# A change to a kernel

A Trainium2 kernel in raw Bass. Each change is traced through the code before it is run; then its result is given, and at the end why.

## The inputs

From the reference program:

~~~python
kernel_name = 'mk_gnn_preln_d4_gnn_r64_4ec2b2'
~~~

The reference program's inputs, by name, type and shape:

~~~text
x: float32 [100000, 32]
src: int32 [25000]
dst: int32 [25000]
edge_attr_16: float32 [25000, 16]
edge_attr_3: float32 [25000, 3]
L0_gnn_mu: float32 [32, 3]
L0_gnn_sigma: float32 [32, 3]
L0_gnn_W: float32 [32, 32]
L0_gnn_b: float32 [32]
L1_gnn_W1: float32 [64, 32, 32]
L1_gnn_R1: float32 [32, 32]
L1_gnn_b1: float32 [32]
L1_gnn_g1: float32 [32]
L1_gnn_be1: float32 [32]
L1_gnn_W2: float32 [64, 32, 32]
L1_gnn_R2: float32 [32, 32]
L1_gnn_b2: float32 [32]
L1_gnn_g2: float32 [32]
L1_gnn_be2: float32 [32]
L1_gnn_W3: float32 [64, 32, 32]
L1_gnn_R3: float32 [32, 32]
L1_gnn_b3: float32 [32]
L1_gnn_g3: float32 [32]
L1_gnn_be3: float32 [32]
L3_gnn_w1a: float32 [48, 96]
L3_gnn_b1a: float32 [96]
L3_gnn_w1b: float32 [96, 96]
L3_gnn_b1b: float32 [96]
L3_gnn_w2a: float32 [128, 48]
L3_gnn_b2a: float32 [48]
L3_gnn_w2b: float32 [48, 32]
L3_gnn_b2b: float32 [32]
~~~

## The kernel

This version passes the check below. Parts that the changes do not touch are left out, as marked.

~~~python
from contextlib import ExitStack
import concourse.bass as bass
from concourse import mybir
F32, BF16, I32 = mybir.dt.float32, mybir.dt.bfloat16, mybir.dt.int32
ACT, ALU, AX = mybir.ActivationFunctionType, mybir.AluOpType, mybir.AxisListType
N, F, E = 100000, 32, 25000
P, Q = 128, 4
BLOCKS = 50
EC = BLOCKS * P
EP = Q * EC
ROWS = EP // P
HR = ROWS // 2
# ... lines 13 to 58 left out
def staged(e, *stages):
    most = max(lag for lag, _ in stages)
    start = (most + 5) // 2 * 2
    def single(n):
        for lag, step in stages:
            i = n - lag
            if 0 <= i < BLOCKS:
                step(i, i % 2, i // 2 + 1)
    for n in range(start):
        single(n)
    with e.Fori(start // 2 + 1, BLOCKS // 2 + 1) as r:
        for odd in (0, 1):
            for lag, step in stages:
                k = (odd - lag) % 2
                j = r if odd - lag == k else r - (k + lag - odd) // 2
                step(2 * j - 2 + k, k, j)
    for n in range(BLOCKS, BLOCKS + most):
        single(n)
def ln_centre(pe, s, n, t, i, g, banks=1):
    after(pe, s["x" + n], i + 1)
    after(pe, s["h" + n], i + 1 - banks)
    pe.matmul(t["cen"], g["centre"], t["x"], start=True, stop=True).then_inc(s["cen" + n], 1)
def ln_square(act, s, n, t, i):
    after(act, s["cen" + n], i + 1)
    act.activation(t["sq"], t["cen"], ACT.Square).then_inc(s["sq" + n], 1)
def ln_mean(pe, s, n, t, i, g):
    after(pe, s["sq" + n], i + 1)
    pe.matmul(t["var"], g["mean"], t["sq"], start=True, stop=True).then_inc(s["var" + n], 1)
def ln_root(act, s, n, t, i, g):
    after(act, s["var" + n], i + 1)
    act.activation(t["sd"], t["var"], ACT.Sqrt, bias=g["V"]["eps"]).then_inc(s["sd" + n], 1)
# ... lines 90 to 390 left out
def degrees(nc, g):
    a, sb, psum, MSG, ident = g["a"], g["sb"], g["psum"], g["MSG"], g["ident"]
    scan_phase(nc, g, "cnt", [MSG])
    with ExitStack() as c:
        s = sems(c, nc, "deg", "fix eidx flat rows tr cnt pairs sd rd stg0 stg1 sent0 sent1")
# ... lines 396 to 402 left out
        def _(e):
# ... lines 404 to 408 left out
            for h in range(2):
                e.dma_start(cr[:, h, :], g["cntflat"][h * HR * P:(h + 1) * HR * P].rearrange("(r c) -> r c", c=P)).then_inc(s["rows"], 16)
# ... lines 411 to 415 left out
        def _(e):
            e.wait_ge(s["rows"], 32)
# ... lines 418 to 449 left out
def layer0(nc, g):
    a, V, BD, sb, psum, ident = g["a"], g["V"], g["BD"], g["sb"], g["psum"], g["ident"]
    with ExitStack() as c:
# ... lines 453 to 457 left out
        before = sb(c, "before", [P, P])
# ... lines 459 to 515 left out
        def _(e):
# ... lines 517 to 536 left out
            staged(e, (1, lambda i, k, j: ln_centre(e, s, "e", t, i, g)),
                   (2, weights),
                   (0, enter),
                   (1, lambda i, k, j: ln_mean(e, s, "e", t, i, g)),
                   (2, sums))
        @block.scalar
        def _(e):
# ... lines 544 to 565 left out
            staged(e, (1, lambda i, k, j: ln_square(e, s, "e", t, i)),
# ... lines 567 to 570 left out
                   (1, lambda i, k, j: ln_root(e, s, "e", t, i, g)),
                   (0, squares))
        @block.vector
        def _(e):
# ... lines 575 to 625 left out
            staged(e, (3, sums), (2, split), (2, shared), (2, last_part), (1, exponent), (1, messages))
def place(nc, g):
    V, sb, psum, ident, HS, HDW = g["V"], g["sb"], g["psum"], g["ident"], g["HS"], g["HDW"]
    with ExitStack() as c:
# ... lines 630 to 658 left out
        def _(e):
# ... lines 660 to 669 left out
            staged(e, (0, load), (2, store))
# ... lines 671 to 674 left out
        def _(e):
# ... lines 676 to 687 left out
            staged(e, (1, lambda i, k, j: ln_centre(e, s, "e", te(k), i, g, 2)),
                   (1, lambda i, k, j: ln_centre(e, s, "z", tz(k), i, g, 2)),
                   (0, dense),
                   (1, lambda i, k, j: ln_mean(e, s, "e", te(k), i, g)),
                   (0, edges),
                   (1, lambda i, k, j: ln_mean(e, s, "z", tz(k), i, g)))
        @block.scalar
        def _(e):
            def rows(i, k, j):
# ... lines 697 to 708 left out
            staged(e, (0, rows),
                   (1, lambda i, k, j: ln_square(e, s, "e", te(k), i)),
                   (1, lambda i, k, j: ln_square(e, s, "z", tz(k), i)),
                   (0, dense),
                   (1, lambda i, k, j: ln_root(e, s, "e", te(k), i, g)),
                   (0, edges),
                   (1, lambda i, k, j: ln_root(e, s, "z", tz(k), i, g)))
        @block.vector
        def _(e):
# ... lines 718 to 735 left out
            staged(e, (0, take), (0, pointers), (1, edges), (1, keep), (1, dense))
# ... lines 737 to 753 left out
def spline(nc, g, l):
    a, V, BD, sb, psum, ident = g["a"], g["V"], g["BD"], g["sb"], g["psum"], g["ident"]
    HS, MSG, basis = g["HS"], g["MSG"], g["basis"]
    with ExitStack() as c:
        s = sems(c, nc, f"sp{l}", "w " + GATHER + " yi0 yi1 yo0 yo1 ex ev lk ey hs hsd t1 t4 cf tt ttc y prod red m mw "
# ... lines 759 to 761 left out
        py = [psum(c, f"py{n}", [P, BANK]) for n in range(3)]
# ... lines 763 to 773 left out
        def _(e):
# ... lines 775 to 779 left out
            staged(e, *([(0, sources)] if l > 1 else []), (1, dense))
        @block.sync
        def _(e):
# ... lines 783 to 791 left out
            staged(e, (0, load), (1, store))
# ... lines 793 to 795 left out
        def _(e):
# ... lines 797 to 806 left out
            def rows(i, k, j):
                after(e, s["hs"], i + 1)
                after(e, s["t4"], i)
                e.transpose(pt[:, :], hs[:, :], ident).then_inc(s["t1"], 1)
# ... lines 811 to 823 left out
            def messages(i, k, j):
                after(e, s["red"], Q * (i + 1))
                after(e, s["mw"], i)
                e.transpose(pm[:, :], msg[:, :, :], ident).then_inc(s["m"], 1)
            tile = [(1, product(q)) for q in range(Q)]
            staged(e, tile[0], (2, messages), *([(0, sources)] if l > 1 else []), tile[1], tile[2], (0, rows), tile[3], (0, columns),
                   (0, dense))
        @block.scalar
        def _(e):
            def norm(i, k, j):
                after(e, s[f"yi{k}"], 16 * j)
                e.activation(yz[:, k], yz[:, k], ACT.Identity, bias=C, scale=A).then_inc(s["zh"], 1)
            def layer(i, k, j):
                after(e, s["ex"], i + 1)
                after(e, s["ey"], i)
                e.activation(v[:, :], px[:, :], ACT.Identity, bias=V[f"b{l - 1}"]).then_inc(s["ev"], 1)
            def states(i, k, j):
                after(e, s["ey"], i + 1)
                after(e, s["t1"], i)
                after(e, s["hsd"], i)
                e.activation(hs[:, :], lk[:, :], ACT.Identity, bias=C, scale=A).then_inc(s["hs"], 1)
            def columns(i, k, j):
                after(e, s["tt"], i + 1)
                after(e, s["y"], Q * (i - 1))
                e.copy(TT[:, k], ptt[:, :, :]).then_inc(s["ttc"], 1)
            def dense(i, k, j):
                after(e, s["zr"], i + 1)
                after(e, s["st"], i - 1)
                after(e, s[f"yo{k}"], 16 * (j - 1))
                e.activation(zv[:, k], pz[:, :], ACT.Identity, bias=V[f"b{l}"]).then_inc(s["zv"], 1)
            staged(e, *([(1, layer), (1, states)] if l > 1 else []), (1, columns), (0, norm), (1, dense))
        @block.vector
        def _(e):
            def layer(i, k, j):
                after(e, s["ev"], i + 1)
                after(e, s["hs"], i)
                e.scalar_tensor_tensor(lk[:, :], v[:, :], SLOPE, v[:, :], ALU.mult, ALU.max).then_inc(s["lk"], 1)
            def residual(i, k, j):
                after(e, s["lk"], i + 1)
                e.tensor_tensor(lk[:, :], lk[:, :], at(HS, i), ALU.add).then_inc(s["ey"], 1)
            def states(i, k, j):
                if l > 1:
                    after(e, s["hs"], i + 1)
                    copy(e, at(HS, i), hs[:, :]).then_inc(s["hsd"], 1)
                else:
                    after(e, s["t1"], i)
                    copy(e, hs[:, :], at(HS, i)).then_inc(s["hs"], 1)
            def factors(i, k, j):
                b0, b1 = (basis[:, d].rearrange("p (q b) k -> p q b k", q=Q)[:, :, bass.ds(i, 1)].rearrange("p q b k -> p (q b) k") for d in range(2))
                after(e, s["prod"], Q * (i - 1))
                e.tensor_tensor(cf[:, k], bc(b1, KS), bc_mid(b0, KS), ALU.mult).then_inc(s["cf"], 1)
            def spread(i, k, j):
                b2 = basis[:, 2].rearrange("p (q b) k -> p q b k", q=Q)[:, :, bass.ds(i, 1)].rearrange("p q b k -> p (q b) k")
                after(e, s["t1"], i + 1)
                after(e, s["tt"], i)
                e.tensor_tensor(T4[:, :, :, :], bc_mid(pt[:, :].rearrange("p (q f) -> p q f", q=Q), KS), bc(b2, F), ALU.mult).then_inc(s["t4"], 1)
            def leaky(i, k, j):
                after(e, s["zv"], i + 1)
                e.scalar_tensor_tensor(zv[:, k], zv[:, k], SLOPE, zv[:, k], ALU.mult, ALU.max).then_inc(s["zl"], 1)
            def statistics(i, k, j):
                after(e, s["zy"], i + 1)
                e.bn_stats(g["stats"][:, bass.ds(i, 1), :].rearrange("p b c -> p (b c)"), zv[:, k]).then_inc(s["st"], 1)
            def product(q):
                def step(i, k, j):
                    n = Q * i + q + 1
                    if q == 0:
                        after(e, s["cf"], i + 1)
                    after(e, s["y"], n)
                    after(e, s["red"], n - 2)
                    e.tensor_tensor(prod[:, q % 2], py[bank[q]][:, :].rearrange("p (k f) -> p k f", f=F),
                                    bc(cf[:, k, q].rearrange("p a b -> p (a b)"), F), ALU.mult).then_inc(s["prod"], 1)
                return step
            def reduction(q):
                def step(i, k, j):
                    if q == 0:
                        after(e, s["m"], i)
                    after(e, s["prod"], Q * i + q + 1)
                    e.tensor_reduce(msg[:, q, :], prod[:, q % 2].rearrange("p k f -> p f k"), AX.X, ALU.add).then_inc(s["red"], 1)
                return step
            def write(i, k, j):
                after(e, s["m"], i + 1)
# ... lines 905 to 912 stand in the diff
    V, BD, sb, psum, ident = g["V"], g["BD"], g["sb"], g["psum"], g["ident"]
    HDW, MSG, agg = g["HDW"], g["MSG"], g["agg"]
    with ExitStack() as c:
        s = sems(c, nc, f"re{l}", "mt t ag r0 r1 x v lk y ym st norm p q f n")
        pt, px, pg = psum(c, "pt", [P, 2, BANK]), psum(c, "px", [P, 2, BANK]), psum(c, "pg", [P, 2])
        mt, ag = sb(c, "mt", [P, 2, P]), sb(c, "ag", [P, 2, Q, F])
        v, ym = sb(c, "v", [P, 2, 2, P]), sb(c, "ym", [P, 2, 2, P])
        stats, sums = sb(c, "st2", [P, 2, BLOCKS, 6]), sb(c, "sums", [P, 2, 2])
        f = sb(c, "f", [P, 8])
        block = c.enter_context(nc.Block())
        def hdw(i):
            return HDW[:, bass.ds(i, 1)].rearrange("p b w c -> p (b w) c")
        @block.sync
        def _(e):
            def store(i, k, j):
                after(e, s["ag"], i + 1)
                e.dma_start(g["runs"][0:EP, :].rearrange("(q b p) f -> b p q f", q=Q, b=BLOCKS)[bass.ds(i, 1)].rearrange("b p q f -> (b p) q f"),
                            ag[:, k]).then_inc(s[f"r{k}"], 16)
            each_block(e, store)
            for k in range(2):
                e.wait_ge(s[f"r{k}"], 16 * (BLOCKS // 2))
        @block.tensor
        def _(e):
            def rows(i, k, j):
                after(e, s["mt"], i + 1)
                after(e, s["ag"], i - 1)
                e.transpose(pt[:, k, 0:P], mt[:, k, :], ident).then_inc(s["t"], 1)
            def states(i, k, j):
                after(e, s["ag"], i + 1)
                after(e, s["v"], i - 1)
                e.matmul(px[:, k, 0:2 * P], BD[f"R{l}"], hdw(i), start=True, stop=False, skip_group_check=True)
                e.matmul(px[:, k, 0:P], ag[:, k, :, :], ident, start=False, stop=True, skip_group_check=True).then_inc(s["x"], 1)
            staged(e, (0, rows), (1, states))
            e.wait_ge(s["f"], 1)
            e.matmul(pg[:, :], g["groups"], f[:, 0:2], start=True, stop=True).then_inc(s["p"], 1)
        @block.scalar
        def _(e):
            def body(i, k, j):
                after(e, s["x"], i + 1)
                after(e, s["y"], i - 1)
                e.activation(v[:, k].rearrange("p w c -> p (w c)"), px[:, k, 0:2 * P], ACT.Identity, bias=V[f"b{l}"]).then_inc(s["v"], 1)
            each_block(e, body)
            e.wait_ge(s["q"], 3)
            e.activation(f[:, 4:5], f[:, 4:5], ACT.Sqrt, bias=V["eps"]).then_inc(s["q"], 1)
        @block.gpsimd
        def _(e):
            def states(i, k, j):
                after(e, s["lk"] if l < 3 else s["v"], i + 1)
                e.tensor_tensor(hdw(i), v[:, k], hdw(i), ALU.add).then_inc(s["y"], 1)
            def ends(i, k, j):
                after(e, s["y"], i + 1)
                after(e, s["st"], 2 * (i - 1))
                e.tensor_tensor(ym[:, k], hdw(i), bc_first(at(g["last"], i), 2), ALU.mult).then_inc(s["ym"], 1)
            staged(e, (0, states), (1, ends))
        @block.vector
        def _(e):
            def carried(i, k, j):
                after(e, s["t"], i - 1)
                e.scalar_tensor_tensor(mt[:, k, :], at(g["first"], i), g["carry"][:, 0:1], at(MSG, i), ALU.mult, ALU.add).then_inc(s["mt"], 1)
            def means(i, k, j):
                after(e, s["t"], i + 1)
                after(e, s[f"r{k}"], 16 * (j - 1))
                after(e, s["x"], i - 1)
                e.tensor_tensor(ag[:, k], pt[:, k, 0:P].rearrange("p (q f) -> p q f", q=Q), bc(tiles(g["rcE"], i), F), ALU.mult).then_inc(s["ag"], 1)
            def leaky(i, k, j):
                after(e, s["v"], i + 1)
                e.scalar_tensor_tensor(v[:, k], v[:, k], SLOPE, v[:, k], ALU.mult, ALU.max).then_inc(s["lk"], 1)
            def statistics(i, k, j):
                after(e, s["ym"], i + 1)
                for w in range(2):
                    e.bn_stats(stats[:, w, bass.ds(i, 1), :].rearrange("p b c -> p (b c)"), ym[:, k, w, :]).then_inc(s["st"], 1)
            staged(e, *([(3, leaky)] if l < 3 else []), (1, means), (0, carried), (5, statistics))
            e.wait_ge(s["st"], 2 * BLOCKS)
            for w in range(2):
                e.bn_aggr(sums[:, w, :], stats[:, w].rearrange("p b (t c) -> p (b t) c", c=3)).then_inc(s["n"], 1)
            e.wait_ge(s["n"], 2)
            for w, (mean, var) in enumerate(((sums[:, 0, 0:1], sums[:, 0, 1:2]), (sums[:, 1, 0:1], sums[:, 1, 1:2]))):
                e.scalar_tensor_tensor(var, mean, mean, var, ALU.mult, ALU.add).then_inc(s["n"], 1)
            e.wait_ge(s["n"], 4)
            e.tensor_tensor(f[:, 2:4], sums[:, 0, :], sums[:, 1, :], ALU.subtract).then_inc(s["n"], 1)
# ... lines 993 to 1016 left out
            e.tensor_scalar(flat, flat, V[f"a{l}"], V[f"c{l}"], ALU.mult, ALU.add).then_inc(s["norm"], 1)
def xsd_block(g, i):
    return g["xsd"][bass.ds(i, 1)].rearrange("b p c -> (b p) c")
def hops_start(nc, g):
    V, BD, sb, psum, ident, HS, HDW, MSG = g["V"], g["BD"], g["sb"], g["psum"], g["ident"], g["HS"], g["HDW"], g["MSG"]
    with ExitStack() as c:
        s = sems(c, nc, "hp", GATHER + " xi0 xi1 xo0 xo1 ex ev ey hn hc t1 hm m mw " + ln_sems("e"))
# ... lines 1024 to 1047 left out
        def _(e):
# ... lines 1049 to 1053 left out
            def rows(i, k, j):
                after(e, s["he"], i + 1)
                after(e, s["hm"], i)
                e.transpose(pt[:, :], h[:, k, 0:P], ident).then_inc(s["t1"], 1)
# ... lines 1058 to 1061 left out
            staged(e, (1, lambda i, k, j: ln_centre(e, s, "e", te(k), i, g, 2)),
                   (0, sources),
                   (2, rows),
                   (1, lambda i, k, j: ln_mean(e, s, "e", te(k), i, g)),
                   (2, messages))
        @block.scalar
        def _(e):
            def layer(i, k, j):
# ... lines 1070 to 1072 left out
            def norm(i, k, j):
# ... lines 1074 to 1076 left out
            staged(e, (1, lambda i, k, j: ln_square(e, s, "e", te(k), i)),
                   (0, layer),
                   (0, norm),
                   (1, lambda i, k, j: ln_root(e, s, "e", te(k), i, g)))
        @block.vector
        def _(e):
            def layer(i, k, j):
# ... lines 1084 to 1086 left out
            def messages(i, k, j):
                after(e, s["t1"], i + 1)
                after(e, s["m"], i)
                e.tensor_tensor(hm[:, :, :], pt[:, :].rearrange("p (q f) -> p q f", q=Q), bc(tiles(g["dinvS"], i), F), ALU.mult).then_inc(s["hm"], 1)
            def residual(i, k, j):
# ... lines 1092 to 1096 left out
            def states(i, k, j):
                after(e, s["t1"], i - 1)
# ... lines 1099 to 1104 left out
            def write(i, k, j):
                after(e, s["m"], i + 1)
                copy(e, at(MSG, i), pm[:, :]).then_inc(s["mw"], 1)
            staged(e, (3, write), (0, layer), (2, messages), (0, residual), (1, states), (1, keep))
def hop_end(nc, g, n):
    sb, psum, ident, HDW, MSG = g["sb"], g["psum"], g["ident"], g["HDW"], g["MSG"]
    with ExitStack() as c:
# ... lines 1112 to 1125 left out
        def _(e):
            def rows(i, k, j):
# ... lines 1128 to 1130 left out
            def states(i, k, j):
# ... lines 1132 to 1134 left out
            staged(e, (0, rows), (1, states))
        @block.vector
        def _(e):
# ... lines 1138 to 1145 left out
            def states(i, k, j):
# ... lines 1147 to 1149 left out
            staged(e, (0, carried), (1, sums), (3, states))
def hop_gather(nc, g, n):
    sb, psum, ident, HS, MSG = g["sb"], g["psum"], g["ident"], g["HS"], g["MSG"]
    with ExitStack() as c:
        s = sems(c, nc, f"hg{n}", GATHER + " t hs hm m mw")
        pt, pm = psum(c, "pt", [P, P]), psum(c, "pm", [P, P])
        gx, st, hm = sb(c, "gx", [P, 2, Q, F]), sb(c, "st", [P, 2, Q], I32), sb(c, "hm", [P, Q, F])
        block = c.enter_context(nc.Block())
        @block.gpsimd
        def _(e):
            def step(i, k, j):
                after(e, s["hm"], i - 1)
                gather(e, s, st, k, j, i, g["ptrI"], g["runs"], gx, s["t"])
            each_block(e, step)
        @block.tensor
        def _(e):
            def step(i, k, j):
                after(e, s[f"got{k}"], 64 * j)
                after(e, s["hs"], i)
                e.transpose(pt[:, :], gx[:, k, :, :], ident).then_inc(s["t"], 1)
                after(e, s["hm"], i + 1)
                after(e, s["mw"], i)
                e.transpose(pm[:, :], hm[:, :, :], ident).then_inc(s["m"], 1)
            each_block(e, step)
        @block.vector
        def _(e):
            def step(i, k, j):
                after(e, s[f"got{k}"], 64 * j)
                after(e, s["m"], i)
                e.tensor_tensor(hm[:, :, :], gx[:, k], bc(tiles(g["dinvS"], i), F), ALU.mult).then_inc(s["hm"], 1)
                after(e, s["t"], i + 1)
                e.tensor_tensor(at(HS, i), pt[:, :], at(HS, i), ALU.add).then_inc(s["hs"], 1)
                after(e, s["m"], i + 1)
                copy(e, at(MSG, i), pm[:, :]).then_inc(s["mw"], 1)
            each_block(e, step)
def dense_end(nc, g):
    V, BD, sb, psum, ident = g["V"], g["BD"], g["sb"], g["psum"], g["ident"]
    with ExitStack() as c:
        s = sems(c, nc, "de", "yi0 yi1 xi0 xi1 oo0 oo1 y3 ab ga gb o ov o2 ot oc xc zero " + ln_sems("1") + " " + ln_sems("2"))
        cen1, var1, cen2, var2 = (psum(c, n, [P, NB]) for n in ("cen1", "var1", "cen2", "var2"))
        pa, pb, po = psum(c, "pa", [P, NB]), psum(c, "pb", [P, NB]), psum(c, "po", [P, NB])
        pt = psum(c, "pt", [NP, 4, P])
        yi, y, xi, x, xc = (g["MSG"][:, 2 * n * NB:2 * (n + 1) * NB].rearrange("p (k c) -> p k c", k=2) for n in range(5))
        h1, h2 = g["MSG"][:, 10 * NB:11 * NB], g["MSG"][:, 11 * NB:12 * NB]
        sq1, sd1, sq2, sd2 = (sb(c, n, [P, NB]) for n in ("sq1", "sd1", "sq2", "sd2"))
        ga, gb, o = sb(c, "ga", [P, NB]), sb(c, "gb", [P, NB]), sb(c, "o", [P, NB])
        zero = sb(c, "zero", [P, 1])
        ot = sb(c, "ot", [NP, 2, Q, 4, F])
        def t1(k):
            return {"x": y[:, k], "cen": cen1[:, :], "sq": sq1[:, :], "var": var1[:, :], "sd": sd1[:, :], "rs": sd1[:, :], "h": h1}
        def t2(k):
            return {"x": x[:, k], "cen": cen2[:, :], "sq": sq2[:, :], "var": var2[:, :], "sd": sd2[:, :], "rs": sd2[:, :], "h": h2}
        block = c.enter_context(nc.Block())
        outv = g["out"].rearrange("(q b p n) f -> b p q (n f)", q=Q, b=BLOCKS, p=NP)
        @block.sync
        def _(e):
            def load(i, k, j):
                after(e, s["x1"], i - 1)
                e.dma_start(yi[:, k], g["yf"][bass.ds(i + 3 * BLOCKS, 1)].rearrange("b p c -> (b p) c")).then_inc(s[f"yi{k}"], 16)
                e.dma_start(xi[:, k], g["x0f"][bass.ds(i, 1)].rearrange("b p c -> (b p) c")).then_inc(s[f"xi{k}"], 16)
            def store(i, k, j):
                after(e, s["oc"], i + 1)
                e.dma_start(outv[bass.ds(i, 1)].rearrange("b p q w -> (b p) q w"), ot[:, k].rearrange("p q n f -> p q (n f)")).then_inc(s[f"oo{k}"], 16)
            staged(e, (0, load), (4, store))
            for k in range(2):
                e.wait_ge(s[f"oo{k}"], 16 * (BLOCKS // 2))
        @block.tensor
        def _(e):
            def rows(i, k, j):
                after(e, s["o2"], i + 1)
                after(e, s["oc"], i)
                for n in range(4):
                    mm = e.transpose(pt[:, n, :], o[:, n * NP:(n + 1) * NP], ident)
                mm.then_inc(s["ot"], 1)
            def hidden(i, k, j):
                after(e, s["h2"], i + 1)
                after(e, s["gb"], i)
                e.matmul(pa[:, :], BD["w2aA"], h2, start=True, stop=True)
                e.matmul(pb[:, :], BD["w2aB"], h2, start=True, stop=True).then_inc(s["ab"], 1)
            def result(i, k, j):
                after(e, s["ga"], i + 1)
                after(e, s["gb"], i + 1)
# ... lines 1232 to 1244 stand in the diff
                after(e, s[f"yi{k}"], 16 * j)
                after(e, s["x2"], i - 1)
                e.activation(y[:, k], yi[:, k], ACT.Identity, bias=V["c3"], scale=V["a3"]).then_inc(s["y3"], 1)
            def rows(i, k, j):
                after(e, s["ot"], i + 1)
                after(e, s[f"oo{k}"], 16 * (j - 1))
                e.copy(ot[:, k].rearrange("p q n f -> p n q f"), pt[:, :, :].rearrange("p n (q f) -> p n q f", q=Q)).then_inc(s["oc"], 1)
            def hidden(i, k, j):
                after(e, s["ab"], i + 1)
                after(e, s["o"], i)
                e.activation(ga[:, :], pa[:, :], ACT.Relu, bias=V["b2aA"]).then_inc(s["ga"], 1)
                e.activation(gb[:, :], pb[:, :], ACT.Relu, bias=V["b2aB"]).then_inc(s["gb"], 1)
            def result(i, k, j):
# ... lines 1258 to 1271 stand in the diff
                after(e, s["h1"], i + 1)
                after(e, s["xc"], i - 1)
                e.scalar_tensor_tensor(x[:, k], h1, 0.25, y[:, k], ALU.mult, ALU.add).then_inc(s["x2"], 1)
            def second(i, k, j):
                after(e, s["ab"], i)
                ln_vector(e, s, "2", t2(k), i)
            staged(e, (1, lambda i, k, j: ln_vector(e, s, "1", t1(k), i)),
                   (1, hops),
                   (2, second))
        @block.gpsimd
        def _(e):
            e.memset(zero[:, :], 0.0).then_inc(s["zero"], 1)
            e.wait_ge(s["zero"], 1)
            def enter(i, k, j):
                after(e, s[f"xi{k}"], 16 * j)
                after(e, s["y3"], i + 1)
                e.tensor_tensor(y[:, k], xi[:, k], y[:, k], ALU.add).then_inc(s["x1"], 1)
            def result(i, k, j):
                after(e, s["ov"], i + 1)
                e.tensor_tensor(o[:, :], o[:, :], xc[:, k], ALU.add).then_inc(s["o2"], 1)
            def keep(i, k, j):
                after(e, s["x2"], i + 1)
                after(e, s["o2"], i - 1)
                e.tensor_tensor(xc[:, k], x[:, k], zero[:, :].broadcast_to([P, NB]), ALU.add).then_inc(s["xc"], 1)
            staged(e, (0, enter), (3, result), (1, keep))
def edge_mlp(nc, g):
    V, BD, sb, psum, ident, HS, HDW, MSG = g["V"], g["BD"], g["sb"], g["psum"], g["ident"], g["HS"], g["HDW"], g["MSG"]
    with ExitStack() as c:
        s = sems(c, nc, "em", GATHER + " xi0 xi1 xo0 xo1 at0 at1 pad t hs hc att atc j h1 m mw " + ln_sems("e"))
        px, pat = psum(c, "px", [P, P]), psum(c, "pat", [P, P])
        cen, var = psum(c, "cen", [P, 2, BANK]), psum(c, "var", [P, 2 * P])
        pj, pm = psum(c, "pj", [P, 3, P]), psum(c, "pm", [P, 2, P])
        gx, st = sb(c, "gx", [P, 2, Q, F]), sb(c, "st", [P, 2, Q], I32)
        hs, x, xi = sb(c, "hs", [P, P]), sb(c, "x", [P, 2, 2 * P]), sb(c, "xi", [P, 2, 2 * P])
        sq, sd, h = sb(c, "sq", [P, 2 * P]), sb(c, "sd", [P, 2, 2 * P]), sb(c, "h", [P, 2, 2 * P])
        atr, atf, h1 = sb(c, "atr", [P, 2, Q, F]), sb(c, "atf", [P, 2, P]), sb(c, "h1", [P, 3, P])
        def te(k):
            return {"x": x[:, k], "cen": cen[:, k, 0:2 * P], "sq": sq[:, :], "var": var[:, :], "sd": sd[:, k], "rs": sd[:, k], "h": h[:, k]}
        block = c.enter_context(nc.Block())
        @block.gpsimd
        def _(e):
            each_block(e, lambda i, k, j: gather(e, s, st, k, j, i, g["ptrI"], g["runs"], gx, s["t"]))
        @block.sync
        def _(e):
            e.wait_ge(s["pad"], 2)
            def load(i, k, j):
                after(e, s["xe"], i - 1)
                e.dma_start(xi[:, k], xsd_block(g, i)).then_inc(s[f"xi{k}"], 16)
                after(e, s["att"], i - 1)
                e.dma_start(atr[:, k, :, 0:DE], g["attr16"].rearrange("(q b p) d -> b p q d", q=Q, b=BLOCKS)[bass.ds(i, 1)]
                            .rearrange("b p q d -> (b p) q d")).then_inc(s[f"at{k}"], 16)
            def store(i, k, j):
                after(e, s["xe"], i + 1)
                e.dma_start(xsd_block(g, i), x[:, k]).then_inc(s[f"xo{k}"], 16)
            each_block_ahead(e, load, store)
            for k in range(2):
                e.wait_ge(s[f"xo{k}"], 16 * (BLOCKS // 2))
        @block.tensor
        def _(e):
            def sources(i, k, j):
                after(e, s[f"got{k}"], 64 * j)
                after(e, s["hs"], i)
                e.transpose(px[:, :], gx[:, k, :, :], ident).then_inc(s["t"], 1)
            def attributes(i, k, j):
                after(e, s[f"at{k}"], 16 * j)
                after(e, s["atc"], i)
                e.transpose(pat[:, :], atr[:, k, :, :], ident).then_inc(s["att"], 1)
            def hidden(i, k, j):
                after(e, s["he"], i + 1)
                after(e, s["atc"], i + 1)
                after(e, s["h1"], i)
                for n in range(3):
                    e.matmul(pj[:, n, :], BD[f"w1x{n}"], h[:, k, 0:P], start=True, stop=False)
                    mm = e.matmul(pj[:, n, :], BD[f"w1e{n}"], atf[:, k], start=False, stop=True)
                mm.then_inc(s["j"], 1)
            def messages(i, k, j):
                after(e, s["h1"], i + 1)
                after(e, s["mw"], i)
                for w, name in enumerate(("wcA", "wcB")):
                    for n in range(3):
                        mm = e.matmul(pm[:, w, :], BD[f"{name}{n}"], h1[:, n, :], start=(n == 0), stop=(n == 2))
                mm.then_inc(s["m"], 1)
            staged(e, (1, lambda i, k, j: ln_mean(e, s, "e", te(k), i, g)),
                   (0, sources),
                   (2, hidden),
                   (1, attributes),
                   (0, lambda i, k, j: ln_centre(e, s, "e", te(k), i, g, 2)),
                   (2, messages))
        @block.scalar
        def _(e):
# ... lines 1362 to 1365 left out
            def hidden(i, k, j):
# ... lines 1367 to 1369 left out
            staged(e, (1, lambda i, k, j: ln_root(e, s, "e", te(k), i, g)),
                   (2, hidden),
                   (1, attributes),
                   (0, lambda i, k, j: ln_square(e, s, "e", te(k), i)))
        @block.vector
        def _(e):
# ... lines 1376 to 1384 left out
            def residual(i, k, j):
# ... lines 1386 to 1390 left out
            def states(i, k, j):
# ... lines 1392 to 1397 left out
            def write(i, k, j):
# ... lines 1399 to 1401 left out
            staged(e, (3, write), (0, sources), (0, residual), (1, states), (1, keep))
def node_mlp(nc, g):
    V, BD, sb, psum, ident, HDW = g["V"], g["BD"], g["sb"], g["psum"], g["ident"], g["HDW"]
    with ExitStack() as c:
# ... lines 1406 to 1431 left out
        def _(e):
# ... lines 1433 to 1438 left out
            def hidden(i, k, j):
# ... lines 1440 to 1446 left out
            def result(i, k, j):
# ... lines 1448 to 1451 left out
            def rows(i, k, j):
# ... lines 1453 to 1455 left out
            staged(e, (1, hidden), (0, means), (2, rows), (1, result))
        @block.scalar
        def _(e):
            e.wait_ge(s["bias"], 2)
            def hidden(i, k, j):
# ... lines 1461 to 1464 left out
            def result(i, k, j):
# ... lines 1466 to 1468 left out
            def rows(i, k, j):
# ... lines 1470 to 1472 left out
            staged(e, (1, hidden), (2, rows), (1, result))
        @block.vector
        def _(e):
# ... lines 1476 to 1488 left out
            def result(i, k, j):
# ... lines 1490 to 1493 left out
            staged(e, (0, carried), (0, means), (1, result))
# ... lines 1495 to 1577 left out
~~~

## The check

Each version is built for the chip and then run in the instruction-level simulator with its race detector on. The run must end, and the outputs must be finite and agree with the reference within bounds. A version can fail by a data race, a semaphore race, a deadlock, NaN or inf, wrong values, a read of memory that it has not written, or a refusal by the build. The simulator fills memory that was never written with NaN and refuses most reads of bytes that still belong to an earlier tile.

## Change 1, to the kernel above

~~~diff
--- before.py
+++ after.py
@@ -905,8 +905,8 @@
                 copy(e, at(MSG, i), pm[:, :]).then_inc(s["mw"], 1)
             by, total = [(1, product(q)) for q in range(Q)], [(1, reduction(q)) for q in range(Q)]
             source = [(0, layer), (0, residual)] if l > 1 else []
-            staged(e, *([(1, leaky)] if l < 3 else []), by[0], *source[:1], total[0], *source[1:], by[1], total[1], (0, states),
-                   (2, write), by[2], (0, spread), total[2], (0, factors), (1, statistics), by[3], total[3])
+            staged(e, *([(1, leaky)] if l < 3 else []), by[0], total[0], *source[:1], by[1], *source[1:], total[1], by[2], (0, states),
+                   (2, write), (0, spread), total[2], (0, factors), (1, statistics), by[3], total[3])
             e.wait_ge(s["st"], BLOCKS)
             e.bn_aggr(g["agg"][:, 0:2], g["stats"][:, :, :].rearrange("p b (t c) -> p (b t) c", c=3)).then_inc(s["ag"], 1)
 def run_end(nc, g, l):
@@ -1232,13 +1232,13 @@
                 after(e, s["ov"], i)
                 e.matmul(po[:, :], BD["w2bA"], ga[:, :], start=True, stop=False)
                 e.matmul(po[:, :], BD["w2bB"], gb[:, :], start=False, stop=True).then_inc(s["o"], 1)
-            staged(e, (0, lambda i, k, j: ln_centre(e, s, "1", t1(k), i, g)),
-                   (3, rows),
-                   (0, lambda i, k, j: ln_mean(e, s, "1", t1(k), i, g)),
-                   (1, lambda i, k, j: ln_centre(e, s, "2", t2(k), i, g)),
-                   (2, hidden),
-                   (1, lambda i, k, j: ln_mean(e, s, "2", t2(k), i, g)),
-                   (2, result))
+            staged(e, (1, lambda i, k, j: ln_mean(e, s, "1", t1(k), i, g)),
+                   (2, lambda i, k, j: ln_centre(e, s, "2", t2(k), i, g)),
+                   (4, rows),
+                   (3, hidden),
+                   (2, lambda i, k, j: ln_mean(e, s, "2", t2(k), i, g)),
+                   (0, lambda i, k, j: ln_centre(e, s, "1", t1(k), i, g)),
+                   (3, result))
         @block.scalar
         def _(e):
             def norm(i, k, j):
@@ -1258,14 +1258,14 @@
                 after(e, s["o"], i + 1)
                 after(e, s["ot"], i)
                 e.activation(o[:, :], po[:, :], ACT.Identity, bias=V["b2b"]).then_inc(s["ov"], 1)
-            staged(e, (0, norm),
+            staged(e, (2, lambda i, k, j: ln_root(e, s, "1", t1(k), i, g)),
+                   (3, lambda i, k, j: ln_square(e, s, "2", t2(k), i)),
+                   (0, norm),
+                   (5, rows),
+                   (4, hidden),
+                   (3, lambda i, k, j: ln_root(e, s, "2", t2(k), i, g)),
                    (1, lambda i, k, j: ln_square(e, s, "1", t1(k), i)),
-                   (4, rows),
-                   (1, lambda i, k, j: ln_root(e, s, "1", t1(k), i, g)),
-                   (2, lambda i, k, j: ln_square(e, s, "2", t2(k), i)),
-                   (3, hidden),
-                   (2, lambda i, k, j: ln_root(e, s, "2", t2(k), i, g)),
-                   (3, result))
+                   (4, result))
         @block.vector
         def _(e):
             def hops(i, k, j):
~~~

### Trace

1. The hunks, in order.
 - Spline, vector queue: only the order of stages changes. `total[0]` moves ahead of `layer`, `by[1]` ahead of `residual`, and `by[2]` ahead of `states` and `write`. It touches, among others, prod, py, lk, hs and msg, and the semaphores prod, red, y, m, ey, hs.
 - `dense_end`, tensor queue: lags and order change. mean1 goes from 0 to 1, centre2 from 1 to 2, rows from 3 to 4, hidden from 2 to 3, mean2 from 1 to 2 and result from 2 to 3. centre1 stays at 0 but moves near the end.
 - `dense_end`, scalar queue: root1 goes from 1 to 2, square2 from 2 to 3, rows from 4 to 5, hidden from 3 to 4, root2 from 2 to 3 and result from 3 to 4. norm stays at 0 but becomes third; square1 stays at 1 but becomes seventh.
 - The sync, vector and gpsimd queues of `dense_end` are unchanged.

2. Spline: does `total[0]` before `layer` wait for something later? In trip n it reduces tile n-1. It waits `after(e, s["m"], i)` with i = n-1, so for messages(n-2). On the tensor queue those are second in trip n and wait red ≥ 4(n-1), which the vector's `total[3]` for tile n-2 reached in trip n-1. That is satisfied.

3. Spline: do the two `prod` slots keep their order? For tile i, by[1] needs red ≥ 4i, by[2] needs red ≥ 4i+1 (`n - 2` with n = 4i+3), and by[3] needs red ≥ 4i+2. The new order is by0, total0, by1, total1, by2, total2, by3, total3, so each needed reduction is already issued. by[2] writes slot 0 only after total[0] has counted. For i = 0 the values are 0, 1, 2; for i = 49 they are 196, 197, 198. This closes.

4. Spline: does by[2] ahead of `states(0)` form a cycle with the tensor queue? The tensor order is `tile[0], messages, sources, tile[1], tile[2], rows, tile[3], columns, dense`. tile[2] stands ahead of rows, and rows is what needs hs(n). For l > 1, hs comes from the scalar's states after `residual`, which stays ahead of by[2]; for l = 1 it comes from the vector's states after by[2]. `spread`, which needs t1 ≥ n+1, still follows states. The waits inside the tensor's `product` are left out, so nothing is concluded about them; the printed waits show no cycle.

5. `dense_end`, lag arithmetic. For the scalar queue most = 5, so start = 10//2*2 = 10 and the register loop begins at r = 6. For lag 5, odd 0: k = 1, j = r-3, i = 2r-7 = n-5, which is right. The tensor queue has most = 4 and start = 8. The last trips drain with range(50, 55) and range(50, 54). Every tile is covered.

6. `dense_end`, tensor against scalar. Tensor trip n: mean1(n-1), centre2(n-2), rows(n-4), hidden(n-3), mean2(n-2), centre1(n), result(n-3). Scalar trip m: root1(m-2), square2(m-3), norm(m), rows(m-5), hidden(m-4), root2(m-3), square1(m-1), result(m-4).
 - Every scalar wait on a tensor result is on tensor trip m-1 or earlier, among them root1(m-2) on mean1(m-2), square2(m-3) on centre2(m-3), rows(m-5) on rows(m-5), hidden(m-4) on hidden(m-4), root2(m-3) on mean2(m-3), square1(m-1) on centre1(m-1), result(m-4) on result(m-4).
 - Tensor trip n asks for scalar trip n, or the first five places of trip n+1. mean2(n-2) needs square2(n-2), second in scalar trip n+1; that needs centre2(n-2), second in tensor trip n. result(n-3) needs the scalar's hidden(n-3), fifth in trip n+1; that needs hidden(n-3), fourth in tensor trip n.
 - These two queues alone are acyclic.

7. Vector and gpsimd. norm(m) waits `after(e, s["x2"], i - 1)`, so for hops(m-2). That needs ln_vector of tile m-2, fed by root1(m-2), first in scalar trip m. The vector's preceding `second(m-4)` needs root2(m-4), in scalar trip m-1. keep(m-4), needed by hops(m-2), follows gpsimd result(m-6), which is fed by the scalar's result(m-6) in trip m-2. This closes.

8. Sync queue. It runs `staged(e, (0, load), (4, store))`, so trip n issues load(n) and then store(n-4). store waits `after(e, s["oc"], i + 1)`. The waits block the queue in program order, so load(m) cannot issue before store(m-5) has passed its wait. Is oc then produced ahead of the point where load(m) is needed?
 - store(m-5) needs oc ≥ m-4, which the scalar's rows(m-5) increments: `.then_inc(s["oc"], 1)`.
 - The scalar now runs rows(m-5) in trip m, fourth, directly after norm(m).
 - norm(m) waits `after(e, s[f"yi{k}"], 16 * j)`, the completion of load(m).
 - So norm(m) needs load(m), which needs store(m-5) past its wait, which needs rows(m-5), which sits behind norm(m).

9. First trip with real numbers.
 - Sync: load(0), load(1), load(2), load(3), load(4), then store(0) with oc ≥ 1. load(5) is queued behind that.
 - Scalar trips 0 to 4 contain no rows stage, because n-5 < 0, so oc = 0. In trip 5: root1(3), square2(2), then norm(5) with k = 1, j = 5//2+1 = 3, waiting yi1 ≥ 48.
 - Loads 1 and 3 have brought yi1 to 32. The third increment belongs to load(5).
 - rows(0), the only source of oc = 1, follows norm(5) in the same scalar queue. No other printed line increments oc or yi1.
 - The old order closed this: with lag 4, rows(0) ran in trip 4, ahead of norm(5). Both queues are in straight-line singles here (starts 8 and 10), so no register arithmetic is involved.

10. Does anything let an engine slip past? The Trainium skill's PSUM page states that the ScalarE queue is strict FIFO, so rows(0) cannot overtake norm(5). The DMA page states that any semaphore wait for a DMA happens on the issuing sequencer before dispatch, so load(5) cannot overtake store(0)'s wait. The cycle does not depend on timing.

11. Remaining places: could a race come sooner? sq1 is rewritten by square1(i) only after centre1(i), which waits h1 ≥ i; ln_vector of tile i-1 came after its root and mean, so mean1(i-1) has read sq1. sq2 has the same chain through h2. `y` is rewritten by norm(i) after hops(i-2), and pt by rows(i) after oc ≥ i. None of the changed lags removes a wait, and no operand changes.

12. Weighing. The spline reorder closes as far as printed lines show, and the tensor and scalar queues agree with each other. The unchanged sync queue does not agree with the new scalar lag: rows at lag 5 placed after norm at lag 0, against stores at lag 4 ahead of the next load. The forecast is a deadlock in `dense_end`, with the scalar at norm(5) on yi1 ≥ 48 and sync at store(0) on oc ≥ 1, certain on every schedule.

Verdict before the run: it deadlocks (chance of passing: 3 in 100).

### Result

The version deadlocked.

~~~text
DeadlockException: Deadlock detected!
simulate(): machine quiescent with 10 timeline(s) still parked — deadlock:
  Core 0: SP waits for ACT, ACT waits for SP.
  The program has branches, so an instruction said to be still to come may never run.
  Core 0: SP is stuck at I-8530 (DMACopy, kernel.py:1212): de_oc (Sem244) is 0 and must be >= 1. ACT I-8943 (TensorCopy, kernel.py:1251) would add 1, but comes 2 instructions after I-8940, where ACT is stuck; 11 more instructions would add to it.
  Core 0: ACT is stuck at I-8940 (EventSemaphore, just before kernel.py:1247): de_yi1 (Sem137) is 32 and must be >= 48. SP I-8532 (DMACopy, kernel.py:1208) would add 16, but comes 1 instruction after I-8530, where SP is stuck; 2 more instructions would add to it.
  Core 0: DVE is stuck at I-9221 (Reciprocal, kernel.py:132): de_sd2 (Sem110) is 2 and must be >= 3. ACT I-8949 (Activation, kernel.py:89) would add 1, but comes 6 instructions after I-8940, where ACT is stuck; 9 more instructions would add to it.
  Core 0: PL is stuck at I-9327 (TensorTensor, kernel.py:1291): de_ov (Sem247) is 1 and must be >= 2. ACT I-8954 (Activation, kernel.py:1260) would add 1, but comes 9 instructions after I-8940, where ACT is stuck; 10 mor
~~~

## Trying a fix

Steps 8 and 9 found it: SP at `de_oc` 0 of 1 is `store(0)`, ACT at `de_yi1` 32 of 48 is `norm(5)`. `(5, rows)` behind `norm` set it off. Store lag 5 issues `load(5)` first and keeps the new scalar order.

~~~diff
--- before.py
+++ after.py
@@ -1211,5 +1211,5 @@
                 after(e, s["oc"], i + 1)
                 e.dma_start(outv[bass.ds(i, 1)].rearrange("b p q w -> (b p) q w"), ot[:, k].rearrange("p q n f -> p q (n f)")).then_inc(s[f"oo{k}"], 16)
-            staged(e, (0, load), (4, store))
+            staged(e, (0, load), (5, store))
             for k in range(2):
                 e.wait_ge(s[f"oo{k}"], 16 * (BLOCKS // 2))
~~~

Now `load(m)` stands behind `store(m-6)`, whose `rows(m-6)` runs in scalar trip m-1, before `norm(m)`. Sync starts its register loop after 10 singles and drains with `range(50, 55)`, covering 50 stores. `rows(i)` needs `store(i-2)`, already issued. No buffer or count changes. Recounting all five queues shows no second cycle and no lost ordering; the left-out lines of `ln_vector` are the main remaining risk. Chance of passing: 90 in 100.

The patched version passed the check.

The pass confirms that the cycle in `dense_end` is gone, and the check found no second fault behind it; the patched version was not run on a chip. The patch cures the fault: it keeps the new spline, tensor and scalar orders. It gives up only the earlier place of stores 0 to 44, each of which now follows one more load. Placing `(5, rows)` ahead of `(0, norm)` is another place to mend, not run here.

## Why change 1 failed

A wait blocks everything behind it in its own queue, so a store placed ahead of a load may not depend on a stage that stands behind the consumer of that load. This follows from the code's waits and from the queue order, for which step 10 names the Trainium skill's pages. Before the change, `(4, rows)` put rows(0) in scalar trip 4, ahead of norm(5). A chip would hang too (not run).

The trace in hindsight. The forecast was right. Steps 8 and 9 decided it, and their counts and the starts in step 5 hold when recounted.

Step 4 left the tensor `product` waits open because those lines are left out, and steps 7 and 11 lean on the unprinted `ln_vector`. The deadlock itself could say little about steps 7 and 11. The patched version keeps the spline order and all the new lags and ran to the end with correct outputs and no reported race, which supports steps 2 to 4, 6, 7 and 11, though no run tested one hunk alone. The trace named no second fault, and none showed.

To carry over. When a stage's lag grows in one engine's software pipeline, compare it with the lags on the unchanged DMA queue: a store waiting ahead of the next load must not depend on a stage queued behind the consumer of that load. Check the first trip in which the delayed stage runs, with real semaphore values.
